# A change to a kernel

A Trainium2 kernel in raw Bass. Each change is traced through the code before it is run; then its result is given, and at the end why.

## The inputs

From the reference program:

~~~python
kernel_name = 'mk_metaformer_d2_conv_nhwc128_r4_13f1d5'
~~~

The reference program's inputs, by name, type and shape:

~~~text
x: float32 [1, 128, 128, 32]
L0_conv_mask: float32 [1, 128, 128]
L0_conv_ln1_w: float32 [32]
L0_conv_ln1_b: float32 [32]
L0_conv_pi_w: float32 [32, 32]
L0_conv_pi_b: float32 [32]
L0_conv_gi_w: float32 [32, 32]
L0_conv_gi_b: float32 [32]
L0_conv_ln2_w: float32 [16]
L0_conv_ln2_b: float32 [16]
L0_conv_po_w: float32 [16, 32]
L0_conv_po_b: float32 [32]
L0_conv_go_w: float32 [16, 32]
L0_conv_go_b: float32 [32]
L0_ffn_W: float32 [32, 32]
L0_ffn_V: float32 [32, 32]
L0_ffn_gamma: float32 [32]
L0_ffn_beta: float32 [32]
L1_conv_mask: float32 [1, 128, 128]
L1_conv_ln_in_w: float32 [32]
L1_conv_ln_in_b: float32 [32]
L1_conv_w_ap: float32 [32, 32]
L1_conv_b_ap: float32 [32]
L1_conv_w_ag: float32 [32, 32]
L1_conv_b_ag: float32 [32]
L1_conv_w_bp: float32 [32, 32]
L1_conv_b_bp: float32 [32]
L1_conv_w_bg: float32 [32, 32]
L1_conv_b_bg: float32 [32]
L1_conv_ln_out_w: float32 [32]
L1_conv_ln_out_b: float32 [32]
L1_conv_w_z: float32 [32, 32]
L1_conv_b_z: float32 [32]
L1_conv_w_g: float32 [32, 32]
L1_conv_b_g: float32 [32]
L1_ffn_router_w: float32 [32, 8]
L1_ffn_router_b: float32 [8]
L1_ffn_expert_w: float32 [8, 32, 32]
L1_ffn_expert_b: float32 [8, 32]
~~~

## The kernel

This version passes the check below. Parts that the changes do not touch are left out, as marked.

~~~python
from contextlib import ExitStack
import concourse.bass as bass
from concourse import mybir
ALU = mybir.AluOpType
ACT = mybir.ActivationFunctionType
AX = mybir.AxisListType
F32 = mybir.dt.float32
BF16 = mybir.dt.bfloat16
I32 = mybir.dt.int32
P = 128
C = 32
D2 = C // 2
S = P // C
TILES = P // S
HALF = P // 2
GROUP = 4
GROUPS = TILES // GROUP
BANK = 512
EXPERTS = 8
# ... lines 20 to 22 left out
SWEPT = CHUNK - FIRST
# ... lines 24 to 39 stand in the diff
        def sb(name, shape, dt=F32):
            return ctx.enter_context(nc.sbuf_tensor(name, shape, dt))
        def sem(name):
            return ctx.enter_context(nc.semaphore(name))
        x = sb("x", [P, P, C])
        squares = sb("squares", [P, P * C])
        gated = sb("gated", [P, 2 * C, P])
        gated_t = sb("gated_t", [P, 2 * C, P])
        prod = sb("prod", [P, C * P])
        out_gate = sb("out_gate", [P, P, C])
        xn = sb("xn", [P, 2, GROUP, P])
        xt = sb("xt", [P, 2, GROUP, P])
# ... lines 52 to 62 left out
        xd = gated[:, 0:C, :]
        ident = sb("ident", [P, P])
        blk4 = sb("blk4", [P, S])
        blk8 = sb("blk8", [P, 2 * S])
        rep32 = sb("rep32", [C, P])
        rep16 = sb("rep16", [D2, P])
        mid32 = sb("mid32", [C, P])
        mid16 = sb("mid16", [D2, P])
        w_mean = sb("w_mean", [C, 2])
        avg4 = sb("avg4", [P, P])
        raw = sb("raw", [C + 1, NRAW])
        rep_w = sb("rep_w", [P, NRAW + 2 * C])
        raw_s = sb("raw_s", [C, NRAW])
        raw_o = sb("raw_o", [D2 + 1, 2 * C])
        raw_os = sb("raw_os", [D2, 2 * C])
# ... lines 78 to 81 left out
        w_c = sb("w_c", [P, 2, S, 2 * C])
# ... lines 83 to 89 stand in the diff
        w_bs = sb("w_bs", [P, P])
# ... lines 91 to 96 left out
        b_full = sb("b_full", [P, NROW])
# ... lines 98 to 101 left out
        rows = sb("rows", [P, NROW], BF16)
# ... lines 103 to 105 left out
        bn = sb("bn", [P, 12])
# ... lines 107 to 111 left out
        E8 = EXPERTS
        rank = sb("rank", [P, E8])
        lg, pr, eq, sel1, sel2, wgt = (
# ... lines 115 to 121 stand in the diff
        ld_x = [sem(f"ld_x{n}") for n in range(4)]
        ld_m = sem("ld_m")
# ... lines 124 to 129 stand in the diff
        a_scaled = sem("a_scaled")
# ... lines 131 to 133 left out
        w_repeated = sem("w_repeated")
        w_kept = sem("w_kept")
        o_built = sem("o_built")
        wv_built = sem("wv_built")
# ... lines 138 to 145 stand in the diff
        e_turn = sem("e_turn")
# ... lines 147 to 166 left out
        d_logits = sem("d_logits")
        chosen = sem("chosen")
        d_exp = sem("d_exp")
# ... lines 170 to 174 left out
        bn_done = sem("bn_done")
# ... lines 176 to 178 left out
        def chain(eng, ins):
            steps[0] += 1
            ins.then_inc(dve_step, 1)
            eng.wait_ge(dve_step, steps[0])
        class Norm:
            def __init__(self, name, chans, scale, eps):
                self.chans, self.scale, self.eps = chans, scale, eps
                self.squared = sem(name + "_squared")
# ... lines 187 to 192 stand in the diff
        LAST = len(PIECES) - 1
        WHOLE = -1
        def piece(t, p):
            lo, hi = (0, P) if p == WHOLE else PIECES[p]
# ... lines 197 to 228 left out
        def fused_dve(dve, nm, src, ready, scale, gate, meanwhile=None, late=None):
# ... lines 230 to 278 left out
        both = dict(scale=1.0 + EPS_LN, eps=EPS_LN * EPS_C)
# ... lines 280 to 300 left out
        p_a, p_o, p_b, p_c, p_z, p_d = (Proj(n) for n in ("pa", "po", "pb", "pc", "pz", "pd"))
        def groups(eng, head, tail, last=True):
# ... lines 303 to 345 left out
        def turn_group(pe, pj, tiles=GROUP):
# ... lines 347 to 354 left out
        def copy_group(act, pj, tiles=GROUP):
# ... lines 356 to 362 left out
        def row(v):
            return v.rearrange("(a n) -> a n", a=1)
        def col(v):
            return v.rearrange("(n a) -> n a", a=1)
# ... lines 367 to 373 left out
        def weights():
# ... lines 375 to 380 left out
            for n, k in enumerate(("ag", "bg", "ap", "bp", "g", "z")):
                w.append((raw[0:C, 64 + 32 * n:96 + 32 * n], a["L1_conv_w_" + k]))
                w.append((raw[C:C + 1, 64 + 32 * n:96 + 32 * n], row(a["L1_conv_b_" + k])))
            for n, k in ((1, "L1_conv_ln_in_"), (2, "L1_conv_ln_out_")):
                w.append((lnv[:, 2 * n:2 * n + 1], col(a[k + "w"])))
# ... lines 386 to 398 stand in the diff
            def load_x(q):
                sp.dma_start(x_q(q), a["x"][0, :, q * QT:(q + 1) * QT, :]).then_inc(ld_x[q], 16)
            load_x(0)
            load_x(1)
            for dst, src in weights_a()[3:]:
                sp.dma_start(dst, src).then_inc(ld_a, 16)
            load_x(2)
            load_x(3)
            sp.dma_start(mask_a[:, :], a["L0_conv_mask"][0]).then_inc(ld_m, 16)
# ... lines 408 to 415 stand in the diff
            c = slice(lo, hi)
            chained(eng, eng.tensor_copy(b_hi[:, c], b_full[:, c]))
            chained(eng, eng.tensor_tensor(b_rest[:, c], b_full[:, c], b_hi[:, c], ALU.subtract))
            chained(eng, eng.tensor_copy(b_mid[:, c], b_rest[:, c]))
            chained(eng, eng.tensor_tensor(b_rest2[:, c], b_rest[:, c], b_mid[:, c], ALU.subtract))
            chained(eng, eng.tensor_scalar(rows[:, c], b_hi[:, c], third[:, 0:1], None, ALU.mult))
            chained(eng, eng.tensor_scalar(b_mid[:, c], b_mid[:, c], third[:, 1:2], None, ALU.mult))
            chained(eng, eng.tensor_scalar(b_rest2[:, c], b_rest2[:, c], third[:, 2:3], None, ALU.mult))
            chained(eng, eng.tensor_tensor(rows[:, c], rows[:, c], b_mid[:, c], ALU.add))
            chained(eng, eng.tensor_tensor(rows[:, c], rows[:, c], b_rest2[:, c], ALU.add))
        def block_diag(eng, dst, src, blk, nb, cols):
            return eng.tensor_tensor(dst, src.unsqueeze(1).to_broadcast([P, nb, cols]),
                                     blk[:, :].unsqueeze(2).to_broadcast([P, nb, cols]), ALU.mult)
        @block.gpsimd
        def _(pool):
            psteps = [0]
            def then(eng, ins):
                psteps[0] += 1
                ins.then_inc(pool_step, 1)
                eng.wait_ge(pool_step, psteps[0])
            def select(t, w, op, fill, base, mult, pattern):
                v = t[:, :].rearrange("p (a b) -> p a b", b=w) if w else t[:, :]
                return pool.affine_select(out=v, in_=v, compare_op=op, fill=fill, base=base,
# ... lines 439 to 449 stand in the diff
            select(rep32, C, ALU.not_equal, 1.0, 0, 1, [[0, P // C], [-1, C]])
            then(pool, select(rep16, D2, ALU.not_equal, 1.0, 0, 1, [[0, P // D2], [-1, D2]]))
            pool.tensor_scalar(mid32[:, :], rep32[:, :], 1.0, -1.0 / C, ALU.mult, ALU.add)
            pool.tensor_scalar(mid16[:, :], rep16[:, :], 1.0, -1.0 / D2, ALU.mult, ALU.add)
            pool.tensor_tensor(third[:, :], ident[:, 0:3], ident[:, HALF:HALF + 3], ALU.add)
            pool.drain().then_inc(consts, 1)
            for e in range(EXPERTS):
                pool.memset(rank[:, e:e + 1], float(EXPERTS - e))
            def mask_gated(pj, msk, chans, per):
                def f(g, s, early):
# ... lines 460 to 462 left out
                    for h in range(per):
# ... lines 464 to 467 left out
                        pool.tensor_tensor(v, v, m.to_broadcast([P, chans, n]), ALU.mult).then_inc(pj.masked, 1)
                return f
            fused_pool(pool, n_a, mask_gated(p_a, mask_a, C, 1))
            pool.wait_ge(w_kept, 1)
            for h in range(2):
# ... lines 473 to 480 stand in the diff
                    v = x[:, :, :].rearrange("p (g t) c -> p g (t c)", t=16)[:, bass.ds(g, 1), :]
                    v = v.rearrange("p a n -> p (a n)")
                    pool.tensor_tensor(v, v, sg[:, s, :], ALU.add).then_inc(pj.added, 1)
                return f
            def mask_and_add(g, s, early):
                pool.wait_ge(p_o.used, g + 1)
# ... lines 487 to 491 left out
                add_out(p_o)(g, s, early)
# ... lines 493 to 506 stand in the diff
            def scale_d(p):
                pool.wait_ge(n_d.done, p + 1)
                lo, hi = PIECES[p]
                for g in range(lo // 16, hi // 16):
# ... lines 511 to 536 stand in the diff
            def summed(st, k, b):
# ... lines 538 to 551 left out
            else:
                pe.matmul(summed(0, 0, 0), w_bs[:, :], x_cm[:, 0, :], start=True, stop=False,
                          skip_group_check=True)
                pe.matmul(summed(0, 0, 0), v_next[:, :], ends[:, 1:P + 1], start=False, stop=False,
                          skip_group_check=True)
                pe.matmul(summed(0, 0, 0), v_wrap[:, :], ends[:, 0:P], start=False, stop=True,
                          skip_group_check=True).then_inc(stepped[0], 1)
                pe.matmul(summed(1, 0, 0), w_bs[:, :], x_cm[:, CHUNK, :], start=True, stop=False,
                          skip_group_check=True)
                pe.matmul(summed(1, 0, 0), v_t[:, :], ends[:, P + 1:2 * P + 1], start=False, stop=True,
                          skip_group_check=True).then_inc(stepped[1], 1)
# ... lines 563 to 569 left out
        def sweep_act(act, stepped, state, base, first=0):
            for k in range(first, CHUNK):
                for st in range(2):
                    act.wait_ge(stepped[st], base + k + 1)
                    act.activation(y_cm[:, CHUNK * st + k, :], bank(2 + 2 * st + k % 2)[:, 0:P],
                                   ACT.Sigmoid, bias=bn[:, 9:10]).then_inc(state[st], 1)
# ... lines 576 to 583 stand in the diff
                ins = pe.matmul(dst, lhs, src, start=True, stop=True, skip_group_check=True)
                if signal:
                    ins.then_inc(signal, 1)
# ... lines 587 to 592 left out
            def bias_into(b, key, start=True):
                lo, hi = RAW_O if key == "O" else RAW[key]
                r = rows[:, lo:hi]
                n = hi - lo
                if key == "A":
                    v = rows_a[:, :, :, :].rearrange("p h s o -> p (h s o)").unsqueeze(1)
                    pe.matmul(b.rearrange("p (t n) -> p t n", t=2), ones_h[:, :],
                              v.to_broadcast([P, 2, 2 * S * C]), start=True, stop=False,
                              skip_group_check=True)
                else:
                    k = BANK // n
                    pe.matmul(b.rearrange("p (k o) -> p k o", k=k), ones_h[:, :],
                              r.unsqueeze(1).to_broadcast([P, k, n]), start=True, stop=False,
                              skip_group_check=True)
            def bias_halves(banks, key):
                lo, hi = RAW_O if key == "O" else RAW[key]
# ... lines 609 to 624 stand in the diff
                    pe.wait_ge(pj.copied, g + 1)
                    if not early:
                        pe.wait_ge(pj.used, g - 1)
                    for h in range(2):
                        b = bank(2 + 2 * s + h)
                        bias_into(b, key)
                        for t in range(per):
                            n = BANK // per
                            ins = pe.matmul(b[:, t * n:(t + 1) * n], xt[:, s, per * h + t, :], mms,
                                            start=False, stop=(t == per - 1), skip_group_check=True)
                    ins.then_inc(pj.projected, 1)
                return f
            groups(pe, turn_group(pe, p_a),
# ... lines 638 to 653 stand in the diff
                    pe.wait_ge(w_kept, 1)
                for t in range(4):
                    ins = pe.transpose(bank((q + 1) % 4)[:, t * P:(t + 1) * P], gated[:, 4 * q + t, :], ident[:, :])
# ... lines 657 to 781 left out
            def project_z(g, s, early):
                pe.wait_ge(p_z.copied, g + 1)
                if not early:
                    pe.wait_ge(p_z.used, g - 1)
                bias_into(bank(2 + s), "Z")
                for t in range(GROUP):
                    ins = pe.matmul(bank(2 + s)[:, t * P:(t + 1) * P], xt[:, s, t, :],
                                    w_z[:, :, :].rearrange("p s c -> p (s c)"), start=False,
# ... lines 790 to 833 stand in the diff
                act.dma_start(dst, src).then_inc(ld_a, 16)
            def gates(pj, nbank):
                def f(g, s, early):
                    act.wait_ge(pj.projected, g + 1)
# ... lines 838 to 850 left out
            gates_free = {p_a: p_a.used}
            def x_loaded(p):
                act.wait_ge(ld_x[p], 16)
# ... lines 854 to 862 stand in the diff
                act.activation(gated_t[:, 4 * q:4 * q + 4, :].rearrange("p a b -> p (a b)"),
                               bank(q + 1), ACT.Copy).then_inc(e_copy_a, 1)
# ... lines 865 to 939 left out
            def copy_d(g, s, early):
# ... lines 941 to 950 stand in the diff
            take_square(act, n_d, x, 1, z_summed)
            take_square(act, n_d, x, 2, z_summed)
            copy_d(0, 0, True)
            copy_d(1, 1, True)
# ... lines 955 to 966 stand in the diff
            dve.memset(ones_h[HALF:P, :], 0.0)
# ... lines 968 to 983 left out
            def build_a():
                dve.wait_ge(a_repeated, 2)
                dve.wait_ge(consts, 1)
# ... lines 987 to 992 stand in the diff
                                .unsqueeze(2).to_broadcast([P, 2, S, C])).then_inc(a_built, 1)
            def gate_a(g, s, early):
                dve.wait_ge(p_a.gates, g + 1)
                v = bank(2 + 2 * s, 2).rearrange("p (u h s o) -> p u h s o", u=4, h=2, s=S)[:, :, 0, :, :]
                o = gated[:, 0:C, :].rearrange("p o (g k) -> p g k o", k=16)[:, bass.ds(g, 1), :, :]
                o = o.rearrange("p a (u s) o -> p (a u) s o", s=S)
                dve.tensor_tensor(o, v, sg[:, s, :].rearrange("p (u s o) -> p u s o", u=4, s=S),
# ... lines 1000 to 1010 stand in the diff
                ln_weights(224, 256, 2).then_inc(w_scaled, 1)
# ... lines 1012 to 1061 left out
            dve.tensor_tensor(bn[:, 2:3], mv[:, 1:2], bn[:, 1:2], ALU.add).then_inc(bn_dve, 1)
            dve.wait_ge(bn_pe, 2)
            dve.tensor_scalar(bn[:, 3:4], bank(4)[:, 0:1], EPS_LN, None, ALU.add).then_inc(bn_var, 1)
            dve.wait_ge(bn_act, 1)
            chain(dve, dve.reciprocal(bn[:, 5:6], bn[:, 4:5]))
# ... lines 1067 to 1076 stand in the diff
                dve.wait_ge(s_state[st], SWEPT)
# ... lines 1078 to 1135 left out
            def gate_z(g, s, early):
# ... lines 1137 to 1140 left out
                dve.tensor_tensor(sg[:, s, :], bank(2 + s), v.rearrange("p a n -> p (a n)"),
                                  ALU.mult).then_inc(p_z.used, 1)
            fused_dve(dve, n_z, prod_t, lambda p: dve.wait_ge(f_kept, 8), scale_group(dve, p_z, C, prod), gate_z)
            def z_added(p):
                dve.wait_ge(p_z.added, 2 * (p + 1))
            for q in range(QUARTERS):
                take_sum(dve, n_d, x, q, z_added)
# ... lines 1148 to 1171 stand in the diff
                    ins = dve.tensor_tensor(of(lg), logits, each(0), ALU.subtract)
                elif n == 2:
                    ins = dve.scalar_tensor_tensor(of(eq), of(lg), 0.0, ranks, ALU.is_equal, ALU.mult)
                elif n == 3:
                    ins = dve.tensor_reduce(small(1), of(eq), AX.X, ALU.max)
                elif n == 4:
                    ins = dve.tensor_tensor(of(sel1), of(eq), each(1), ALU.is_equal)
                elif n == 5:
                    ins = dve.scalar_tensor_tensor(of(lg), of(sel1), -2.0, of(pr), ALU.mult, ALU.add)
                elif n == 6:
                    ins = dve.tensor_reduce(small(2), of(lg), AX.X, ALU.max)
                elif n == 7:
                    ins = dve.tensor_tensor(of(eq), of(lg), each(2), ALU.is_equal)
                elif n == 8:
                    ins = dve.tensor_tensor(of(eq), of(eq), ranks, ALU.mult)
                elif n == 9:
                    ins = dve.tensor_reduce(small(3), of(eq), AX.X, ALU.max)
                elif n == 10:
                    ins = dve.tensor_tensor(of(sel2), of(eq), each(3), ALU.is_equal)
# ... lines 1191 to 1194 left out
                elif n == 13:
                    ins = dve.tensor_tensor(of(sel2), of(sel2), of(pr), ALU.mult)
                elif n == 14:
                    ins = dve.tensor_tensor(of(sel1), of(sel1), of(sel2), ALU.add)
# ... lines 1199 to 1238 stand in the diff
        "L1_conv_ln_in_b", "L1_conv_w_ap", "L1_conv_b_ap", "L1_conv_w_ag", "L1_conv_b_ag", "L1_conv_w_bp",
        "L1_conv_b_bp", "L1_conv_w_bg", "L1_conv_b_bg", "L1_conv_ln_out_w", "L1_conv_ln_out_b", "L1_conv_w_z",
        "L1_conv_b_z", "L1_conv_w_g", "L1_conv_b_g", "L1_ffn_router_w", "L1_ffn_router_b", "L1_ffn_expert_w",
# ... lines 1242 to 1258 left out
~~~

## The check

Each version is built for the chip and then run in the instruction-level simulator with its race detector on. The run must end, and the outputs must be finite and agree with the reference within bounds. A version can fail by a data race, a semaphore race, a deadlock, NaN or inf, wrong values, a read of memory that it has not written, or a refusal by the build. The simulator fills memory that was never written with NaN and refuses most reads of bytes that still belong to an earlier tile.

## Change 1, to the kernel above

~~~diff
--- before.py
+++ after.py
@@ -24,16 +24,16 @@
 EPS_LN = 1e-5
 EPS_C = 1e-6
 STEPS = 16
-POOL_SLOTS = 1
+K3 = 3 * S * EXPERTS
 SAME = 2.0 ** -22
 ROOT = float(0x5F3759DF)
 CUBIC = 0.375
 RAW = {"A": (0, 64), "C": (64, 192), "G": (192, 224), "Z": (224, 256), "R": (256, 264),
-       "E": (264, 520), "W": (520, 552), "V": (552, 584), "gamma": (584, 585), "beta": (585, 586)}
-NRAW = 586
-RAW_O = (520, 584)
-NROW = 584
-LN_OF = {"A": 0, "C": 1, "G": 1, "Z": 2, "R": None, "E": None}
+       "W": (264, 296), "V": (296, 328), "gamma": (328, 329), "beta": (329, 330)}
+NRAW = 330
+RAW_O = (264, 328)
+NROW = 328
+LN_OF = {"A": 0, "C": 1, "G": 1, "Z": 2, "R": None}
 def build(nc, a, out):
     ctx = ExitStack()
     with ctx:
@@ -83,7 +83,15 @@
         w_g = sb("w_g", [P, S, C])
         w_z = sb("w_z", [P, S, C])
         w_r = sb("w_r", [P, S, EXPERTS])
-        w_e = sb("w_e", [P, S, EXPERTS * C])
+        w_x = sb("w_x", [P, 2, C])
+        rmid = sb("rmid", [P, P])
+        ident_b = sb("ident_b", [P, P], BF16)
+        pick = sb("pick", [P, S, 2, P], BF16)
+        eighth = sb("eighth", [P, 16])
+        slot8 = sb("slot8", [P, S])
+        e_full = sb("e_full", [P, 3, C])
+        e_part = sb("e_part", [P, 3, C], BF16)
+        e_bias = sb("e_bias", [P, 3, S, C], BF16)
         w_b = sb("w_b", [P, S, C])
         v_b = sb("v_b", [P, S, C])
         w_bt = sb("w_bt", [P, P])
@@ -115,7 +123,18 @@
             gated_t[:, 8 * n:8 * n + 8, :].rearrange("p a b -> p (a b)").rearrange("p (j e) -> p j e", e=E8)
             for n in range(6))
         red = sb("red", [P, 8, P])
-        mixed = prod[:, 0:2 * S * E8 * C].rearrange("p (b s e c) -> p b s e c", b=2, s=S, e=E8)
+        w_flat = wgt.rearrange("p j e -> p (j e)")
+        w_rest = gated_t[:, 48:56, :].rearrange("p a b -> p (a b)")
+        spare = gated[:, C:2 * C, :].rearrange("p a b -> p (a b)").bitcast(BF16)
+        w_t = spare[0:K3, 0:TILES * P]
+        w3 = spare[:, TILES * P:TILES * P + TILES * K3].rearrange("p (u k n) -> p u k n", u=TILES, k=3)
+        q_sum = xt[:, :, :, :].rearrange("p a b c -> p a (b c)")
+        def xr(u):
+            v = out_gate[:, :, :].rearrange("p j c -> p (j c)")
+            return v[:, BANK * (u % 8):BANK * (u % 8) + BANK]
+        def xw(u):
+            t = squares if u % 8 >= 4 else prod
+            return t[:, 2 * BANK * (u % 4):2 * BANK * (u % 4) + 2 * BANK].rearrange("p (h n) -> p h n", h=2)
         ps = ctx.enter_context(nc.psum_tensor("ps", [P, 8 * BANK], F32))
         def bank(b, n=1):
             return ps[:, b * BANK:(b + n) * BANK]
@@ -124,6 +143,7 @@
         ld_mc = sem("ld_mc")
         ld_a = sem("ld_a")
         ld_w = sem("ld_w")
+        ld_e = sem("ld_e")
         stored = sem("stored")
         pool_step = sem("pool_step")
         consts = sem("consts")
@@ -138,8 +158,17 @@
         wv_turned = sem("wv_turned")
         wv_kept = sem("wv_kept")
         rest_built = sem("rest_built")
+        e_built = sem("e_built")
         dve_step = sem("dve_step")
-        halved = sem("halved")
+        w_cast = sem("w_cast")
+        w_left = sem("w_left")
+        wt_turned = sem("wt_turned")
+        wt_kept = sem("wt_kept")
+        xr_spread = sem("xr_spread")
+        xr_kept = sem("xr_kept")
+        w_spread = sem("w_spread")
+        q_kept = sem("q_kept")
+        q_turned = sem("q_turned")
         weighed = sem("weighed")
         bn_pe = sem("bn_pe")
         bn_dve = sem("bn_dve")
@@ -187,6 +216,8 @@
                 self.done = sem(name + "_done")
         QUARTERS = 4
         QT = P // QUARTERS
+        HALVES = 2
+        HT = P // HALVES
         def bcast(v, n):
             return v.unsqueeze(2).to_broadcast([P, v.shape[1], n])
         PIECES = ((0, 32), (32, 64), (64, 128))
@@ -386,13 +417,15 @@
                 w.append((lnv[:, 2 * n + 1:2 * n + 2], col(a[k + "b"])))
             w.append((raw[0:C, 256:264], a["L1_ffn_router_w"]))
             w.append((raw[C:C + 1, 256:264], row(a["L1_ffn_router_b"])))
-            w.append((raw[0:C, 264:520].rearrange("d (e c) -> d e c", e=EXPERTS),
-                      a["L1_ffn_expert_w"].rearrange("e d c -> d e c")))
-            w.append((raw[C:C + 1, 264:520], row(a["L1_ffn_expert_b"].rearrange("e c -> (e c)"))))
-            w.append((raw[0:C, 520:552], a["L0_ffn_W"]))
-            w.append((raw[0:C, 552:584], a["L0_ffn_V"]))
-            w.append((raw[0:C, 584:585], col(a["L0_ffn_gamma"])))
-            w.append((raw[0:C, 585:586], col(a["L0_ffn_beta"])))
+            w.append((raw[0:C, 264:296], a["L0_ffn_W"]))
+            w.append((raw[0:C, 296:328], a["L0_ffn_V"]))
+            w.append((raw[0:C, 328:329], col(a["L0_ffn_gamma"])))
+            w.append((raw[0:C, 329:330], col(a["L0_ffn_beta"])))
+            return w
+        def weights_e():
+            w = [(w_x[:, :, :], a["L1_ffn_expert_w"].rearrange("(h e) d c -> (e d) h c", h=2))]
+            for k in range(3 * S):
+                w.append((e_full[EXPERTS * k:EXPERTS * (k + 1), 0, :], a["L1_ffn_expert_b"]))
             return w
         @block.sync
         def _(sp):
@@ -408,8 +441,10 @@
             for dst, src in weights():
                 sp.dma_start(dst, src).then_inc(ld_w, 16)
             sp.dma_start(mask_c[:, :], a["L1_conv_mask"][0]).then_inc(ld_mc, 16)
+            for dst, src in weights_e():
+                sp.dma_start(dst, src).then_inc(ld_e, 16)
             for g in range(GROUPS):
-                sp.wait_ge(p_d.added, 4 * (g + 1))
+                sp.wait_ge(p_d.added, g + 1)
                 sp.dma_start(out[0, :, 16 * g:16 * g + 16, :], x[:, 16 * g:16 * g + 16, :]).then_inc(stored, 16)
             sp.wait_ge(stored, 16 * GROUPS)
         def split_rows(eng, chained, lo, hi):
@@ -439,11 +474,14 @@
                                           pattern=pattern, channel_multiplier=mult)
             pool.memset(blk4[:, :], 1.0)
             pool.memset(blk8[:, :], 1.0)
+            pool.memset(eighth[:, :], 1.0)
             pool.memset(ident[:, :], 0.0)
             pool.memset(rep32[:, :], 0.0)
             then(pool, pool.memset(rep16[:, :], 0.0))
             select(blk4, 0, ALU.is_ge, 0.0, 0, 1, [[-C, S]])
+            select(eighth, 0, ALU.is_ge, 0.0, 0, 1, [[-EXPERTS, 16]])
             then(pool, select(blk8, 0, ALU.is_ge, 0.0, 0, 1, [[-D2, 2 * S]]))
+            select(eighth, 0, ALU.is_ge, 0.0, EXPERTS - 1, -1, [[EXPERTS, 16]])
             select(blk4, 0, ALU.is_ge, 0.0, C - 1, -1, [[C, S]])
             select(blk8, 0, ALU.is_ge, 0.0, D2 - 1, -1, [[D2, 2 * S]])
             select(ident, 0, ALU.not_equal, 1.0, 0, 1, [[-1, P]])
@@ -473,8 +511,8 @@
                 block_diag(pool, w_o[:, h, :, :], rep_w[:, NRAW + C * h:NRAW + C * (h + 1)], blk8, 2 * S, C)
             split_rows(pool, then, *RAW_O)
             pool.drain().then_inc(o_built, 1)
-            block_diag(pool, w_b[:, :, :], rep_w[:, 520:552], blk4, S, C)
-            block_diag(pool, v_b[:, :, :], rep_w[:, 552:584], blk4, S, C).then_inc(wv_built, 1)
+            block_diag(pool, w_b[:, :, :], rep_w[:, 264:296], blk4, S, C)
+            block_diag(pool, v_b[:, :, :], rep_w[:, 296:328], blk4, S, C).then_inc(wv_built, 1)
             def add_out(pj):
                 def f(g, s, early):
                     pool.wait_ge(pj.used, g + 1)
@@ -493,14 +531,30 @@
             with pool.Fori(0, GROUPS // 2) as it:
                 mask_and_add(2 * it, 0, False)
                 mask_and_add(2 * it + 1, 1, False)
-            split_rows(pool, then, 64, 520)
+            split_rows(pool, then, 64, 264)
             for h in range(2):
                 block_diag(pool, w_c[:, h, :, :], rep_w[:, 64 + 64 * h:128 + 64 * h], blk4, S, 2 * C)
             block_diag(pool, w_g[:, :, :], rep_w[:, 192:224], blk4, S, C)
             block_diag(pool, w_z[:, :, :], rep_w[:, 224:256], blk4, S, C)
             block_diag(pool, w_r[:, :, :], rep_w[:, 256:264], blk4, S, EXPERTS)
-            then(pool, block_diag(pool, w_e[:, :, :], rep_w[:, 264:520], blk4, S, EXPERTS * C))
             pool.drain().then_inc(rest_built, 1)
+            then(pool, pool.tensor_copy(ident_b[:, :], ident[:, :]))
+            for k in range(3):
+                rs = slice(C * k, C * k + C)
+                then(pool, pool.tensor_copy(pick[rs, :, :, :].rearrange("p s h (e d) -> p (s h e) d", d=C),
+                                            ident[rs, rs].unsqueeze(2).to_broadcast([C, C, C])))
+            then(pool, pool.tensor_tensor(slot8[:, :], eighth[:, 0:S], eighth[:, S:2 * S], ALU.add))
+            then(pool, pool.tensor_tensor(slot8[:, :], slot8[:, :], eighth[:, 2 * S:3 * S], ALU.add))
+            pool.wait_ge(ld_e, 16 * len(weights_e()))
+            for k in range(2):
+                then(pool, pool.tensor_copy(e_part[0:K3, k, :], e_full[0:K3, k, :]))
+                then(pool, pool.tensor_tensor(e_full[0:K3, k + 1, :], e_full[0:K3, k, :], e_part[0:K3, k, :],
+                                              ALU.subtract))
+            then(pool, pool.tensor_copy(e_part[0:K3, 2, :], e_full[0:K3, 2, :]))
+            for k in range(3):
+                pool.tensor_tensor(e_bias[0:K3, k, :, :], e_part[0:K3, k, :].unsqueeze(1).to_broadcast([K3, S, C]),
+                                   slot8[0:K3, :].unsqueeze(2).to_broadcast([K3, S, C]), ALU.mult)
+            pool.drain().then_inc(e_built, 1)
             pool.wait_ge(ld_mc, 16)
             fused_pool(pool, n_c, mask_gated(p_c, mask_c, 2 * C, 2))
             fused_pool(pool, n_z, add_out(p_z))
@@ -511,26 +565,18 @@
                     scale_group(pool, p_d, C, x_flat)(g, g % 2, g < 2)
             for p in range(len(PIECES)):
                 scale_d(p)
-            def reduce_experts(u, s):
-                m = mixed[:, s, :, :, :]
-                n = EXPERTS // 2
-                mine = m[:, S - POOL_SLOTS:S, :, :]
-                pool.wait_ge(weighed, u + 1)
-                pool.tensor_tensor(mine[:, :, 0:n, :], mine[:, :, 0:n, :], mine[:, :, n:2 * n, :],
-                                   ALU.add).then_inc(halved, 1)
-                pool.wait_ge(p_d.used, u + 1)
-                for lvl in range(2):
-                    pool.wait_ge(halved, 3 * u + lvl + 1)
-                    n //= 2
-                    pool.tensor_tensor(m[:, :, 0:n, :], m[:, :, 0:n, :], m[:, :, n:2 * n, :],
-                                       ALU.add).then_inc(halved, 1)
-                pool.wait_ge(halved, 3 * u + 3)
-                v = x[:, :, :].rearrange("p (u t) c -> p u t c", t=S)[:, bass.ds(u, 1), :, :]
-                v = v.rearrange("p a t c -> p (a t) c")
-                pool.tensor_tensor(v, v, m[:, :, 0, :], ALU.add).then_inc(p_d.added, 1)
-            with pool.Fori(0, TILES // 2) as it:
-                reduce_experts(2 * it, 0)
-                reduce_experts(2 * it + 1, 1)
+            def split_weights(h):
+                part = slice(HT * EXPERTS * h, HT * EXPERTS * (h + 1))
+                def three(k):
+                    return w3[:, 16 * h:16 * h + 16, k, :]
+                def tiles(t):
+                    return t[:, part].rearrange("p (u n) -> p u n", u=16)
+                pool.wait_ge(w_cast, 2 * h + 1)
+                pool.tensor_tensor(tiles(w_rest), tiles(w_flat), three(0), ALU.subtract).then_inc(w_left, 1)
+                pool.wait_ge(w_cast, 2 * h + 2)
+                pool.tensor_tensor(three(2), tiles(w_rest), three(1), ALU.subtract).then_inc(w_left, 1)
+            split_weights(0)
+            split_weights(1)
         def flat(t, J):
             return t[:, bass.ds(J, 1), :].rearrange("p a i -> p (a i)") if not isinstance(J, int) else t[:, J, :]
         def sweep_pe(pe, stepped, state, base, first=False):
@@ -576,8 +622,6 @@
         def keep_ends(dve, signal):
             dve.tensor_copy(ends[:, 1:P + 1], y_cm[:, 2 * CHUNK - 1, :])
             dve.tensor_copy(ends[:, P + 1:2 * P + 1], y_cm[:, CHUNK - 1, :]).then_inc(signal, 1)
-        def logits_at(q):
-            return 0 if isinstance(q, int) and q == 0 else QUARTERS - q
         @block.tensor
         def _(pe):
             def repeat(dst, src, lhs, signal=None):
@@ -609,16 +653,11 @@
                 n = hi - lo
                 for r in range(2):
                     rs = slice(HALF * r, HALF * r + HALF)
-                    if key == "E":
-                        k = BANK // n
-                        v = rows[rs, lo:hi].unsqueeze(1).to_broadcast([HALF, k, n])
-                        d = banks[r].rearrange("p (k o) -> p k o", k=k)
-                    else:
-                        w = n // 2
-                        k = BANK // n
-                        v = rows[rs, lo:hi].rearrange("p (h o) -> p h o", h=2).unsqueeze(2)
-                        v = v.to_broadcast([HALF, 2, k, w])
-                        d = banks[r].rearrange("p (h s o) -> p h s o", h=2, s=k)
+                    w = n // 2
+                    k = BANK // n
+                    v = rows[rs, lo:hi].rearrange("p (h o) -> p h o", h=2).unsqueeze(2)
+                    v = v.to_broadcast([HALF, 2, k, w])
+                    d = banks[r].rearrange("p (h s o) -> p h s o", h=2, s=k)
                     pe.matmul(d, ones_b[rs, :], v, start=True, stop=False, skip_group_check=True)
             def project(pj, key, mms, per):
                 def f(g, s, early):
@@ -638,16 +677,15 @@
                    project(p_a, "A", w_a[:, :, :, :].rearrange("p h s c -> p (h s c)"), 2))
             pe.wait_ge(w_scaled, 1)
             pe.wait_ge(p_a.copied, GROUPS)
-            repeat(bank(6), raw_s[:, 0:BANK], mid32[:, :])
-            repeat(bank(7)[:, 0:520 - BANK], raw_s[:, BANK:520], mid32[:, :])
-            repeat(bank(7)[:, 520 - BANK:NRAW - BANK], raw_s[:, 520:NRAW], rep32[:, :])
-            repeat(bank(7)[:, NRAW - BANK:NRAW - BANK + 2 * C], raw_os[:, :], mid16[:, :])
+            repeat(bank(6)[:, 0:264], raw_s[:, 0:264], mid32[:, :])
+            repeat(bank(6)[:, 264:NRAW], raw_s[:, 264:NRAW], rep32[:, :])
+            repeat(bank(6)[:, NRAW:NRAW + 2 * C], raw_os[:, :], mid16[:, :])
             repeat(bank(7)[:, 256:256 + 2 * C], raw_o[:, :], lhs_b[0:D2 + 1, 3, :])
-            for key in ("C", "G", "Z", "R", "E"):
+            for key in ("C", "G", "Z", "R"):
                 lo, hi = RAW[key]
                 ln = LN_OF[key]
                 repeat(bank(0)[:, lo - 64:hi - 64], raw[:, lo:hi], lhs_b[:, 4 if ln is None else ln, :],
-                       w_repeated if key == "E" else None)
+                       w_repeated if key == "R" else None)
             pe.wait_ge(p_a.masked, GROUPS)
             for q in range(4):
                 if q == 3:
@@ -790,44 +828,105 @@
                                     stop=(t == 3), skip_group_check=True)
                 ins.then_inc(p_z.projected, 1)
             groups(pe, turn_group(pe, p_z), project_z)
+            pe.wait_ge(e_built, 1)
             pe.wait_ge(p_z.used, GROUPS)
             for b in range(2):
                 bias_into(bank(2 + b), "R")
             def router(g):
                 pe.wait_ge(p_d.copied, g + 1)
-                if g == GROUPS - 2:
-                    pe.wait_ge(chosen, 2)
                 for t in range(GROUP):
                     u = GROUP * g + t
                     n = S * EXPERTS
-                    at = logits_at(g // 2) * QT * EXPERTS + u % (TILES // QUARTERS) * n
-                    ins = pe.matmul(bank(2, 2)[:, at:at + n], xd[:, u, :],
+                    ins = pe.matmul(bank(2, 2)[:, u * n:u * n + n], xd[:, u, :],
                                     w_r[:, :, :].rearrange("p s e -> p (s e)"), start=False, stop=True,
                                     skip_group_check=True)
-                if g % 2:
+                if g % 4 == 3:
                     ins.then_inc(d_logits, 1)
             turn = turn_group(pe, p_d)
-            def experts(u):
-                s = u % 2
+            def spread_x(G, pair):
+                if G == 0 and pair == 0:
+                    pe.wait_ge(p_d.copied, GROUPS)
+                if G or pair:
+                    pe.wait_ge(xr_kept, 4 * G + 2 * pair)
+                for n in range(2):
+                    s = 2 * pair + n
+                    rs = slice(C * s, C * s + C)
+                    ins = pe.matmul(bank(n), rmid[rs, :],
+                                    xd[rs, GROUP * G:GROUP * G + GROUP, :].rearrange("p t i -> p (t i)"),
+                                    start=True, stop=True, skip_group_check=True)
+                ins.then_inc(xr_spread, 1)
+            def turn_weights(h):
+                for n in range(2):
+                    b = bank(n).bitcast(BF16)
+                    for t in range(8):
+                        ins = pe.transpose(b[0:K3, t * P:(t + 1) * P],
+                                           w3[:, 16 * h + 8 * n + t, :, :].rearrange("p k n -> p (k n)"),
+                                           ident_b[:, :])
+                ins.then_inc(wt_turned, 1)
+            def spread_w(G, s):
+                u = 4 * G + s
                 if u >= 2:
                     pe.wait_ge(weighed, u - 1)
-                bias_halves((bank(4 + 2 * s), bank(5 + 2 * s)), "E")
-                for r in range(2):
-                    rs = slice(HALF * r, HALF * r + HALF)
-                    ins = pe.matmul(bank(4 + 2 * s + r), xd[rs, u, :],
-                                    w_e[rs, 2 * r:2 * r + 2, :].rearrange("p s n -> p (s n)"),
-                                    start=False, stop=True, skip_group_check=True)
+                for h in range(2):
+                    ins = pe.matmul(bank(4 + 2 * (s % 2) + h), pick[0:K3, s, h, :],
+                                    w_t[:, GROUP * P * G:GROUP * P * (G + 1)], start=True, stop=True,
+                                    skip_group_check=True)
+                ins.then_inc(w_spread, 1)
+            def project_e(G):
+                if G == 0:
+                    pe.wait_ge(chosen, STEPS + 2)
+                else:
+                    pe.wait_ge(q_kept, G)
+                for k in range(3):
+                    pe.matmul(bank(2), e_bias[0:K3, k, :, :].rearrange("p s c -> p (s c)"),
+                              w_t[:, GROUP * P * G:GROUP * P * (G + 1)], start=(k == 0), stop=False,
+                              skip_group_check=True)
+                pe.wait_ge(weighed, 4 * G + 4)
+                for h in range(2):
+                    for s in range(S):
+                        ins = pe.matmul(bank(2)[C * s:C * s + C, :], w_x[:, h, :], xw(4 * G + s)[:, h, :],
+                                        start=False, stop=(h == 1), skip_group_check=True)
                 ins.then_inc(p_d.projected, 1)
+            def turn_back(G):
+                pe.wait_ge(q_kept, G + 1)
+                if G:
+                    pe.wait_ge(p_d.added, G)
+                for t in range(GROUP):
+                    ins = pe.transpose(bank(3)[:, t * P:(t + 1) * P], q_sum[:, G % 2, t * P:(t + 1) * P],
+                                       ident[:, :])
+                ins.then_inc(q_turned, 1)
             for g in range(GROUPS):
                 turn(g, g % 2, g < 2)
                 if g:
                     router(g - 1)
-                if g == GROUPS - 3:
-                    experts(0)
-                    experts(1)
             router(GROUPS - 1)
-            for u in range(2, TILES):
-                experts(u)
+            spread_x(0, 0)
+            spread_x(0, 1)
+            pe.wait_ge(xr_kept, 4)
+            pe.wait_ge(w_left, 2)
+            turn_weights(0)
+            pe.wait_ge(wt_kept, 2)
+            for G in range(GROUPS):
+                more = G + 1 < GROUPS
+                spread_w(G, 0)
+                if more:
+                    spread_x(G + 1, 0)
+                spread_w(G, 1)
+                if G:
+                    project_e(G - 1)
+                spread_w(G, 2)
+                if more:
+                    spread_x(G + 1, 1)
+                spread_w(G, 3)
+                if G:
+                    turn_back(G - 1)
+                if G == 2:
+                    pe.wait_ge(xr_kept, 4 * G + 8)
+                    pe.wait_ge(w_left, 4)
+                    turn_weights(1)
+                    pe.wait_ge(wt_kept, 4)
+            project_e(GROUPS - 1)
+            turn_back(GROUPS - 1)
         @block.scalar
         def _(act):
             for dst, src in weights_a()[:3]:
@@ -854,9 +953,9 @@
             fused_act(act, n_a, x, x_loaded, copy_group(act, p_a), gates(p_a, P))
             def keep_weights():
                 act.wait_ge(w_repeated, 1)
-                act.activation(rep_w[:, :], bank(6, 2)[:, 0:NRAW + 2 * C], ACT.Copy)
-                act.activation(b_full[:, 520:584], bank(7)[:, 256:320], ACT.Copy)
-                act.activation(b_full[:, 64:520], bank(0)[:, 0:456], ACT.Copy).then_inc(w_kept, 1)
+                act.activation(rep_w[:, :], bank(6)[:, 0:NRAW + 2 * C], ACT.Copy)
+                act.activation(b_full[:, 264:328], bank(7)[:, 256:320], ACT.Copy)
+                act.activation(b_full[:, 64:264], bank(0)[:, 0:200], ACT.Copy).then_inc(w_kept, 1)
             keep_weights()
             for n, q in enumerate((0, 2)):
                 act.wait_ge(e_turn, q + 1)
@@ -941,10 +1040,36 @@
                 act.wait_ge(p_d.turned, g + 1)
                 v = xd.rearrange("p (g t) i -> p g (t i)", t=GROUP)[:, bass.ds(g, 1), :]
                 act.activation(v.rearrange("p a n -> p (a n)"), bank(s), ACT.Copy).then_inc(p_d.copied, 1)
-            def exp_d(q):
-                act.wait_ge(chosen, STEPS * q + 2)
-                act.activation(pr[:, q * QT:(q + 1) * QT, :], lg[:, q * QT:(q + 1) * QT, :],
+            def exp_d(h):
+                act.wait_ge(chosen, STEPS * h + 2)
+                act.activation(pr[:, h * HT:(h + 1) * HT, :], lg[:, h * HT:(h + 1) * HT, :],
                                ACT.Exp).then_inc(d_exp, 1)
+            def cast_weights(h, k):
+                part = slice(HT * EXPERTS * h, HT * EXPERTS * (h + 1))
+                src = w_rest if k else w_flat
+                if k:
+                    act.wait_ge(w_left, 2 * h + 1)
+                else:
+                    act.wait_ge(chosen, STEPS * (h + 1))
+                act.activation(w3[:, 16 * h:16 * h + 16, k, :], src[:, part].rearrange("p (u n) -> p u n", u=16),
+                               ACT.Copy).then_inc(w_cast, 1)
+            def keep_turned(h):
+                act.wait_ge(wt_turned, h + 1)
+                for n in range(2):
+                    at = 8 * P * (2 * h + n)
+                    act.activation(w_t[:, at:at + 8 * P], bank(n).bitcast(BF16)[0:K3, 0:8 * P],
+                                   ACT.Copy).then_inc(wt_kept, 1)
+            def keep_x(G, pair):
+                act.wait_ge(xr_spread, 2 * G + pair + 1)
+                if G >= 2:
+                    act.wait_ge(weighed, 4 * (G - 2) + 2 * pair + 2)
+                for n in range(2):
+                    act.activation(xr(4 * G + 2 * pair + n), bank(n), ACT.Copy).then_inc(xr_kept, 1)
+            def keep_sum(G):
+                act.wait_ge(p_d.projected, G + 1)
+                if G >= 2:
+                    act.wait_ge(q_turned, G - 1)
+                act.activation(q_sum[:, G % 2, :], bank(2), ACT.Copy).then_inc(q_kept, 1)
             def z_summed(p):
                 act.wait_ge(p_z.added, 2 * (p + 1))
             take_square(act, n_d, x, 0, z_summed)
@@ -955,12 +1080,31 @@
             take_square(act, n_d, x, 3, z_summed)
             copy_d(2, 0, False)
             copy_d(3, 1, False)
-            copy_d(4, 0, False)
+            for g in range(4, GROUPS):
+                copy_d(g, g % 2, False)
             exp_d(0)
-            for g in range(5, GROUPS):
-                copy_d(g, g % 2, False)
-            for q in range(1, QUARTERS):
-                exp_d(q)
+            keep_x(0, 0)
+            keep_x(0, 1)
+            cast_weights(0, 0)
+            cast_weights(0, 1)
+            keep_turned(0)
+            for G in range(GROUPS):
+                more = G + 1 < GROUPS
+                if more:
+                    keep_x(G + 1, 0)
+                if G == 2:
+                    cast_weights(1, 0)
+                if G:
+                    keep_sum(G - 1)
+                if G == 2:
+                    cast_weights(1, 1)
+                if more:
+                    keep_x(G + 1, 1)
+                if G == 0:
+                    exp_d(1)
+                if G == 2:
+                    keep_turned(1)
+            keep_sum(GROUPS - 1)
         @block.vector
         def _(dve):
             dve.memset(ones_b[:, :], 1.0)
@@ -987,6 +1131,7 @@
                 for h in range(2):
                     block_diag(dve, w_a[:, h, :, :], bank(6)[:, C * h:C * (h + 1)], blk4, S, C)
                 dve.tensor_scalar(avg4[:, :], bank(7)[:, 0:P], 1.0 / S, None, ALU.mult)
+                dve.tensor_scalar(rmid[:, :], bank(7)[:, 0:P], 1.0, -1.0 / C, ALU.mult, ALU.add)
                 chain(dve, dve.tensor_copy(b_full[:, 0:64], bank(6)[:, 64:128]))
                 split_rows(dve, chain, 0, 64)
                 dve.tensor_copy(rows_a[:, :, :, :], rows[:, 0:64].rearrange("p (h o) -> p h o", h=2)
@@ -1000,11 +1145,11 @@
                                   ALU.mult).then_inc(p_a.used, 1)
             def scale_rest():
                 dve.wait_ge(ld_w, 16 * len(weights()))
-                dve.tensor_copy(raw_s[:, 256:520], raw[0:C, 256:520])
-                dve.tensor_copy(raw_s[:, 552:NRAW], raw[0:C, 552:NRAW])
-                chain(dve, dve.tensor_reduce(w_mean[:, 0:1], raw[0:C, 520:552], AX.X, ALU.add))
+                dve.tensor_copy(raw_s[:, 256:264], raw[0:C, 256:264])
+                dve.tensor_copy(raw_s[:, 296:NRAW], raw[0:C, 296:NRAW])
+                chain(dve, dve.tensor_reduce(w_mean[:, 0:1], raw[0:C, 264:296], AX.X, ALU.add))
                 chain(dve, dve.tensor_scalar(w_mean[:, 1:2], w_mean[:, 0:1], -1.0 / C, None, ALU.mult))
-                dve.tensor_scalar(raw_s[:, 520:552], raw[0:C, 520:552], w_mean[:, 1:2], None, ALU.add)
+                dve.tensor_scalar(raw_s[:, 264:296], raw[0:C, 264:296], w_mean[:, 1:2], None, ALU.add)
                 dve.tensor_copy(lhs_b[0:D2, 3, :], lnv[0:D2, 7:8].to_broadcast([D2, P]))
                 dve.tensor_scalar(raw_os[:, :], raw_o[0:D2, :], lnv[0:D2, 6:7], None, ALU.mult)
                 ln_weights(64, 224, 1)
@@ -1067,10 +1212,10 @@
             chain(dve, dve.tensor_tensor(bn[:, 6:7], bn[:, 5:6], bn[:, 5:6], ALU.mult))
             chain(dve, dve.scalar_tensor_tensor(bn[:, 6:7], bn[:, 6:7], -0.5, bn[:, 3:4], ALU.mult, ALU.mult))
             chain(dve, dve.scalar_tensor_tensor(bn[:, 7:8], bn[:, 6:7], 1.5, bn[:, 5:6], ALU.add, ALU.mult))
-            chain(dve, dve.tensor_tensor(bn[:, 8:9], bn[:, 7:8], rep_w[:, 584:585], ALU.mult))
+            chain(dve, dve.tensor_tensor(bn[:, 8:9], bn[:, 7:8], rep_w[:, 328:329], ALU.mult))
             dve.tensor_scalar(diag[:, :], ident[:, :], bn[:, 8:9], None, ALU.mult).then_inc(bn_dve, 1)
             chain(dve, dve.tensor_tensor(bn[:, 10:11], bn[:, 0:1], bn[:, 8:9], ALU.mult))
-            dve.tensor_tensor(bn[:, 9:10], rep_w[:, 585:586], bn[:, 10:11], ALU.subtract).then_inc(bn_done, 1)
+            dve.tensor_tensor(bn[:, 9:10], rep_w[:, 329:330], bn[:, 10:11], ALU.subtract).then_inc(bn_done, 1)
             dve.wait_ge(bn_pe, 3)
             dve.tensor_copy(w_bs[:, :], bank(4)[:, 0:P]).then_inc(bn_dve, 1)
             for st in range(2):
@@ -1148,24 +1293,21 @@
                 chain(dve, take_squares(dve, n_d, q))
                 if q != 2:
                     take_var(dve, n_d, min(q, LAST))
-            def choose(q, n):
+            def choose(h, n):
                 def of(t):
-                    return t.rearrange("p (q j) e -> p q j e", q=QUARTERS)[:, bass.ds(q, 1), :, :]\
-                        .rearrange("p a j e -> p (a j) e")
+                    return t[:, HT * h:HT * h + HT, :]
                 def small(m):
-                    return red[:, m, :].rearrange("p (q j) -> p q j", q=QUARTERS)[:, bass.ds(q, 1), :]\
-                        .rearrange("p a j -> p (a j)")
+                    return red[:, m, HT * h:HT * h + HT]
                 def each(m):
                     return bcast(small(m), EXPERTS)
-                logits = bank(2, 2).rearrange("p (q j e) -> p q j e", q=QUARTERS, e=EXPERTS)\
-                    [:, bass.ds(logits_at(q), 1), :, :].rearrange("p a j e -> p (a j) e")
-                ranks = rank[:, :].unsqueeze(1).to_broadcast([P, QT, EXPERTS])
+                logits = bank(2 + h).rearrange("p (j e) -> p j e", e=EXPERTS)
+                ranks = rank[:, :].unsqueeze(1).to_broadcast([P, HT, EXPERTS])
                 if n == 0:
-                    dve.wait_ge(d_logits, 1 if isinstance(q, int) and q == 0 else QUARTERS)
+                    dve.wait_ge(d_logits, h + 1)
                 else:
-                    dve.wait_ge(chosen, STEPS * q + n)
+                    dve.wait_ge(chosen, STEPS * h + n)
                 if n == 5:
-                    dve.wait_ge(d_exp, q + 1)
+                    dve.wait_ge(d_exp, h + 1)
                 if n == 0:
                     ins = dve.tensor_reduce(small(0), logits, AX.X, ALU.max)
                 elif n == 1:
@@ -1199,40 +1341,28 @@
                 else:
                     ins = dve.tensor_tensor(of(wgt), of(sel1), each(5), ALU.mult)
                 ins.then_inc(chosen, 1)
-            def weigh(u, s, early):
-                dve.wait_ge(p_d.projected, u + 1)
-                if not early:
-                    dve.wait_ge(p_d.added, u - 1)
-                w = wgt[:, :, :].rearrange("p (u s) e -> p u (s e)", s=S)[:, bass.ds(u, 1), :]
-                w = w.rearrange("p a n -> p (a n)")
-                dve.tensor_tensor(mixed[:, s, :, :, :].rearrange("p s e c -> p (s e) c"),
-                                  bank(4 + 2 * s, 2).rearrange("p (n c) -> p n c", c=C),
-                                  w.unsqueeze(2).to_broadcast([P, S * EXPERTS, C]), ALU.mult)\
-                   .then_inc(weighed, 1)
-            def first_sum(u, s):
-                dve.wait_ge(weighed, u + 1)
-                m = mixed[:, s, 0:S - POOL_SLOTS, :, :]
-                h = EXPERTS // 2
-                dve.tensor_tensor(m[:, :, 0:h, :], m[:, :, 0:h, :], m[:, :, h:EXPERTS, :],
-                                  ALU.add).then_inc(p_d.used, 1)
-            def weigh_quarter(q, first, last):
-                for v in range(TILES // QUARTERS):
-                    u = TILES // QUARTERS * q + v
-                    weigh(u, v % 2, first and v < 2)
-                    if not last:
-                        choose(q + 1, 2 * v)
-                    first_sum(u, v % 2)
-                    if not last:
-                        choose(q + 1, 2 * v + 1)
+            def weigh(u):
+                dve.wait_ge(w_spread, u + 1)
+                dve.wait_ge(xr_kept, u + 1)
+                if u >= 8:
+                    dve.wait_ge(p_d.projected, u // 4 - 1)
+                dve.tensor_tensor(xw(u), bank(4 + 2 * (u % 2), 2).rearrange("p (h n) -> p h n", h=2),
+                                  xr(u).unsqueeze(1).to_broadcast([P, 2, BANK]), ALU.mult).then_inc(weighed, 1)
+            def add_experts(G):
+                dve.wait_ge(q_turned, G + 1)
+                v = x[:, 16 * G:16 * G + 16, :].rearrange("p t c -> p (t c)")
+                dve.tensor_tensor(v, v, bank(3), ALU.add).then_inc(p_d.added, 1)
             for n in range(STEPS):
                 choose(0, n)
-            dve.wait_ge(chosen, STEPS)
-            weigh_quarter(0, True, False)
-            with dve.Fori(1, QUARTERS - 1) as q:
-                dve.wait_ge(chosen, STEPS * q + STEPS)
-                weigh_quarter(q, False, False)
-            dve.wait_ge(chosen, STEPS * QUARTERS)
-            weigh_quarter(QUARTERS - 1, False, True)
+            for G in range(GROUPS):
+                for s in range(S):
+                    weigh(4 * G + s)
+                    if G < 2:
+                        choose(1, 2 * (4 * G + s))
+                        choose(1, 2 * (4 * G + s) + 1)
+                if G:
+                    add_experts(G - 1)
+            add_experts(GROUPS - 1)
 _INS = ["x", "L0_conv_mask", "L0_conv_ln1_w", "L0_conv_ln1_b", "L0_conv_pi_w", "L0_conv_pi_b", "L0_conv_gi_w",
         "L0_conv_gi_b", "L0_conv_ln2_w", "L0_conv_ln2_b", "L0_conv_po_w", "L0_conv_po_b", "L0_conv_go_w",
         "L0_conv_go_b", "L0_ffn_W", "L0_ffn_V", "L0_ffn_gamma", "L0_ffn_beta", "L1_conv_mask", "L1_conv_ln_in_w",
~~~

### Trace

1. Hunks in order.
- Constants: `K3` = 96; RAW loses "E"; NRAW 330, NROW 328.
- SBUF: `w_e` out; `w_x`, `rmid`, `ident_b`, `pick`, `eighth`, `slot8`, `e_full`, `e_part`, `e_bias` in.
- Views: `w_rest`, `w_t`, `w3`, `q_sum`, `xr`, `xw` over gated_t, gated, xt, out_gate, squares, prod.
- Semaphores: `halved` out, eleven in.
- Loads: `weights_e`; SP waits `p_d.added` g+1.
- Pool: `eighth`, slices, `pick`, bias parts; reduce loop replaced by `split_weights`.
- PE: repeats in bank 6, router in banks 2 and 3, new expert pipeline in banks 0-7.
- ACT: casts, `keep_x`, `keep_turned`, `keep_sum`. DVE: `rmid`, halves in `choose`, `weigh`, `add_experts`.

2. Renumbered columns. Bank 6 takes 0:264 (mid32), 264:330 (rep32), 330:394; `rep_w` reads 0:394. All 394 fit 512. Bank 0 takes lo-64, so 0:200, and `b_full[:, 64:264]` reads that. `raw_s` 256:264, 264:296 and 296:330 are written in `scale_rest`, 64:256 by `ln_weights`. `w_repeated` moves to "R", the last key. W at 264, V at 296, gamma 328 and beta 329 agree everywhere printed. Closed.

3. Space. Added: w_x 256, rmid 512, ident_b 256, pick 2048, the rest about 1.4 KiB. Freed: w_e 4096, plus 1 KiB each from raw, raw_s, rep_w and more from rows. Net shrink.

4. View sizes. `spare` is 32*128 fp32 = 8192 bf16; `w_t` 4096 plus `w3` 32*96 = 3072 gives 7168. It starts at row C of gated, clear of `xd` in 0:C. `w_rest` takes rows 48:56, beyond the six slots at 0:48. `xr` is eight of 512 in 4096; `xw` is four of 1024 in each of prod and squares. `q_sum` is [P,2,512].

5. Who last used those bytes? The p_z chain ends at `pe.wait_ge(p_z.used, GROUPS)`; `keep_x` writes out_gate only after `xr_spread`, and PE issues that after `p_d.copied` 8. xt was read last by project_z on PE itself, before `p_d.projected`. squares are read for n_d by DVE under `chain` before DVE writes `xw`. Some bodies are left out; nothing printed contradicts this.

6. Pool constants. `eighth[p,j]` is 1 for 8j <= p <= 8j+7; summing j = s, 4+s, 8+s gives `slot8[p,s]` = 1 when (p//8)%4 == s, right for rows k*32+s*8+e. Both selects are separated by a `then`. `pick` row 32k+n is 1 in column block n = s*8+h*4+e. Rows 0:96 are written, and only `[0:K3]` is read. `e_full` receives 12 DMAs of 8 rows = 96. Pool waits for 16*13, the whole sum, so sharing `ld_e` is sound. The drain raises `e_built` and PE waits on it; `w_x` is covered through the same wait.

7. Values. `rmid` is the repeat matrix minus 1/32, so with 32 rows of slot s it yields x minus its channel mean on each of four copies. This replaces the centred weights. `w3` holds three bf16 parts of each weight; their turned rows times `pick` sum to the weight on partition e*32+d. `w_x` splits (h e) with e of 4, so h and e agree with `pick`. Output rows 32s..32s+31 are c for slot s. `turn_back` gives [i, t*128+s*32+c], matching x[:, 16G+4t+s, c]. Bias parts 3 x 3 through `w_t` give the full product.

8. Operand rules. Matmul K=32 slices at partitions 0, 32, 64, 96, and outputs at the same four: the Trainium skill lists these as tile starts in its TensorE page. Row-tile neighbours use bank 0 and bank 1; the next pair waits `xr_kept`, so no two row tiles share a bank at once. Column tiles in bank 2 have disjoint quadrants, which the PSUM page allows. Transposes write bf16 from bf16, 8*128 elements = 2 KiB, unit step and even runs. Pool touches no PSUM.

9. Accumulation in bank 2. `start=(k == 0)` covers 128 partitions x 512, so bits are cleared and set; the K=128 matmuls then add. Is any other group opened in that bank? Logits half 0 are there, and `chosen` >= 18 is past choose(0) entirely. Bank 3 logits are read at choose(1,0) and (1,1), counts 17 and 18; `turn_back(0)` follows that wait. Router columns: u*32 for u 0..15 in bank 2, 16..31 in bank 3; `d_logits` at g=3 and 7. DVE reads bank 2 while PE writes bank 3: different banks.

10. Split of weights. ACT cast k=0 after chosen 16, w_cast 1; Pool difference, w_left 1; ACT k=1, w_cast 2; Pool third part, w_left 2. PE waits w_left 2, then turns into banks 0,1 after `xr_kept` 4. ACT reaches `keep_turned(0)` with nothing in between that needs PE beyond that.

11. First trip, G=0. PE spread_w(0,0), spread_x(1,0), spread_w(0,1), spread_w(0,2) (weighed 1), spread_x(1,1) (xr_kept 6), spread_w(0,3) (weighed 2). DVE: weigh(0), choose 0-1, weigh(1), choose 2-3, weigh(2), choose 4, then choose 5 needs d_exp 2. ACT: keep_x(1,0), keep_x(1,1), exp_d(1). keep_x(1,1) needs only spread_x(1,1), which needs weigh(0) and keep_x(1,0). No cycle.

12. Middle trip, G=2. ACT keep_x(3,0) needs xr_spread 7 and weighed 6; cast(1,0) needs chosen 32, issued by DVE after weigh(7); keep_sum(1) needs projected 2, that is weighed 8 and q_kept 1; cast(1,1) needs w_left 3, by Pool alone. keep_x(3,1) needs weighed 8. PE then waits xr_kept 16 and w_left 4. DVE weigh(8) needs projected 1, from PE's G=1; weigh(11) needs w_spread 12, issued before PE's stop. No cycle.

13. Slot reuse. `xw(8)` overwrites u=0, read by project_e(0): projected 1 waited. `xr(8)` overwrites u=0: weighed 2 for the pair. spread_w(u) waits weighed u-1, i.e. tile u-2 done on the same banks. `q_sum` slot G%2: keep_sum(2) waits q_turned 1. Bank 3: turn_back(1) waits added 1. Bank 2: project_e(1) waits q_kept 1.

14. Last trip: project_e(7) waits q_kept 7 and weighed 32; keep_sum(7) then turn_back(7), added 8; SP stores eight pieces. `p_d.used` and `halved` lose their increments; the printed waits on them go too. The body of `scale_group` is left out.

15. Weighing. Every new buffer has a writer and an ordered release. The riskiest access is project_e's write of bank 2 and turn_back's of bank 3 over the logits, closed by `pe.wait_ge(chosen, STEPS + 2)`. What remains is a builder refusal at a partition-96 operand, which the TensorE page contradicts. The forecast is a pass.

Verdict before the run: it passes the check (chance of passing: 80 in 100).

### Result

The version passed the check. It also gave the right result on a Trainium2 chip.

## Why change 1 passed

A near version failed with a data race:

~~~text
RaceCondition: Serialization hazard (Pool instruction with Q7 core 2 reading SBUF partitions 32-47 then Pool instruction with Q7 core 0 reading SBUF partitions 32-47): the earlier instruction is Pool instruction #83 and engine Pool is only synchronized with Pool instructions through #82 when the current instruction issues; two Q7 cores both reading, or both writing, the same 16 SBUF partitions at the same time can corrupt data and hang the Pool engine (seen on trn2 hardware). Make the Pool engine wait for the earlier instruction's completion before it issues the current one.
Earlier instruction:
[cut]
~~~

From that version to this one:

~~~diff
--- before.py
+++ after.py
@@ -539,9 +539,9 @@
             block_diag(pool, w_r[:, :, :], rep_w[:, 256:264], blk4, S, EXPERTS)
             pool.drain().then_inc(rest_built, 1)
-            pool.tensor_copy(ident_b[:, :], ident[:, :])
+            then(pool, pool.tensor_copy(ident_b[:, :], ident[:, :]))
             for k in range(3):
                 rs = slice(C * k, C * k + C)
-                pool.tensor_copy(pick[rs, :, :, :].rearrange("p s h (e d) -> p (s h e) d", d=C),
-                                 ident[rs, rs].unsqueeze(2).to_broadcast([C, C, C]))
+                then(pool, pool.tensor_copy(pick[rs, :, :, :].rearrange("p s h (e d) -> p (s h e) d", d=C),
+                                            ident[rs, rs].unsqueeze(2).to_broadcast([C, C, C])))
             then(pool, pool.tensor_tensor(slot8[:, :], eighth[:, 0:S], eighth[:, S:2 * S], ALU.add))
             then(pool, pool.tensor_tensor(slot8[:, :], slot8[:, :], eighth[:, 2 * S:3 * S], ALU.add))
~~~

It could most easily have broken in Pool's new constant block, where `ident` is read by operands with different start partitions. `pool.tensor_copy(ident_b[:, :], ident[:, :])` starts at partition 0, so Q7 core 2 reads partitions 32-47. The `pick` copy with k=1 reads `ident[rs, rs]` with rs 32:64; cores count from the operand start, so core 0 reads 32-47.

In the near version neither copy was wrapped in `then`. Its message names exactly core 2 reading 32-47 followed by core 0 reading 32-47, with Pool synchronized only through #82. Instruction #83 is likely the `ident_b` copy: the k=0 copy covers only 32 partitions and has no core 2.

The passing version wraps both copies in `then`, which increments `pool_step` and executes `eng.wait_ge(pool_step, psteps[0])` before the next issue. The k=1 and k=2 copies, and the `slot8` add that returns to start 0, each follow a completed instruction.

The deciding rule, that two cores must not both read the same 16 partitions at once, comes from the message. The Trainium skill's GPSIMD page supplies only the basis: consecutive Pool instructions are no barrier between cores. Its stated harm is a stale read after a write, not two reads.

The trace in hindsight. The forecast rested on steps 9 to 13, whose wait counts recompute, among them `xr_kept` 16, `w_left` 4 and `chosen` 32 at G=2. Step 6 went through the Pool constants and step 8 the operand rules, but neither asked which Q7 core reads which partitions once `ident[rs, rs]` starts at 32 or 64, so the real risk was never closed. Step 15 named the writes over the logits in banks 2 and 3 as riskiest; that access is ordered as it says. Its open doubt about a partition-96 operand is settled, since the version built and ran, and gave the right result on the chip. Steps 5 and 14 rested partly on left-out bodies, as did step 7 for the contents of `bank(7)` behind `rmid`.

To carry over. When a change adds back-to-back Pool instructions whose SBUF operands, of the same tensor or not, have different start partitions, map each Q7 core from its operand's start and check that a completion wait separates any two that touch the same 16 partitions, reads included.
